# A change to a kernel

A Trainium2 kernel in raw Bass. Each change is traced through the code before it is run; then its result is given, and at the end why.

## The inputs

From the reference program:

~~~python
kernel_name = 'mk_adj_ffn_d1_adj_r2_81d2a6'
_drawn_inputs = setup_inputs
def setup_inputs(seed: int=0):
    np.random.seed(seed)
    _w = jnp.asarray
    def _rec_inputs():
        import jax
        import jax.numpy as jnp
        _gk = jax.random.key(seed)
        x = -0.0002928 + 1 * jax.random.normal(jax.random.fold_in(_gk, 1), (2048, 512), jnp.float32)
        _a = jax.random.bernoulli(jax.random.fold_in(_gk, 2), 0.000976562, (2048, 2048))
        _af = _a.astype(jnp.float32)
        adj = _af
        return (x, adj)
    x, adj = _rec_inputs()
    def _L0_gnn_setup():
        import jax, jax.numpy as jnp
        import numpy as np
        import math
        SENT_DIM = 512
        N_SENT = 2048
        key = jax.random.key(seed)
        ks = jax.random.split(key, 8)
        D = SENT_DIM
        s = 1.0 / math.sqrt(D)
        return {'sent_embed': jax.random.normal(ks[0], (N_SENT, D), dtype=jnp.float32), 'adj_tensor': jax.random.randint(ks[1], (N_SENT, N_SENT), 0, 2).astype(jnp.float32), 'W_q': jax.random.uniform(ks[2], (D, D), jnp.float32, -s, s), 'b_q': jax.random.uniform(ks[3], (D,), jnp.float32, -s, s), 'W_k': jax.random.uniform(ks[4], (D, D), jnp.float32, -s, s), 'b_k': jax.random.uniform(ks[5], (D,), jnp.float32, -s, s), 'W_v': jax.random.uniform(ks[6], (D, D), jnp.float32, -s, s), 'b_v': jax.random.uniform(ks[7], (D,), jnp.float32, -s, s)}
    _L0_gnn_all = _L0_gnn_setup()
    _L0_gnn_in = {k: v for k, v in _L0_gnn_all.items() if k in ('W_q', 'b_q', 'W_k', 'b_k', 'W_v', 'b_v')}
    del _L0_gnn_all
    def _L0_ffn_setup():
        import jax, jax.numpy as jnp
        import numpy as np
        B, S, D, E, K, F = (2, 1024, 512, 8, 2, 1024)
        def _swiglu(x, wg, wu, wd):
            return jax.nn.silu(x @ wg) * (x @ wu) @ wd
        key = jax.random.key(seed)
        ks = jax.random.split(key, 9)
        std = 0.02
        return {'X': jax.random.normal(ks[0], (B, S, D), jnp.float32), 'Wr': jax.random.normal(ks[1], (D, E), jnp.float32) * std, 'Wg_s': jax.random.normal(ks[2], (D, F), jnp.float32) * std, 'Wu_s': jax.random.normal(ks[3], (D, F), jnp.float32) * std, 'Wd_s': jax.random.normal(ks[4], (F, D), jnp.float32) * std, 'Wg': jax.random.normal(ks[5], (E, D, F), jnp.float32) * std, 'Wu': jax.random.normal(ks[6], (E, D, F), jnp.float32) * std, 'Wd': jax.random.normal(ks[7], (E, F, D), jnp.float32) * std}
    _L0_ffn_all = _L0_ffn_setup()
    _L0_ffn_in = {k: v for k, v in _L0_ffn_all.items() if k in ('Wr', 'Wg_s', 'Wu_s', 'Wd_s', 'Wg', 'Wu', 'Wd')}
    del _L0_ffn_all
    return {'x': x, 'adj': adj, 'L0_gnn_W_q': _L0_gnn_in['W_q'], 'L0_gnn_b_q': _L0_gnn_in['b_q'], 'L0_gnn_W_k': _L0_gnn_in['W_k'], 'L0_gnn_b_k': _L0_gnn_in['b_k'], 'L0_gnn_W_v': _L0_gnn_in['W_v'], 'L0_gnn_b_v': _L0_gnn_in['b_v'], 'L0_ffn_Wr': _L0_ffn_in['Wr'], 'L0_ffn_Wg_s': _L0_ffn_in['Wg_s'], 'L0_ffn_Wu_s': _L0_ffn_in['Wu_s'], 'L0_ffn_Wd_s': _L0_ffn_in['Wd_s'], 'L0_ffn_Wg': _L0_ffn_in['Wg'], 'L0_ffn_Wu': _L0_ffn_in['Wu'], 'L0_ffn_Wd': _L0_ffn_in['Wd']}
def setup_inputs(seed=0):
    import zlib
    import numpy as np
    out = dict(_drawn_inputs(seed))
    spreads = {}
    factors = {'L0_gnn_b_q': 30.586, 'L0_gnn_b_k': 64.0, 'L0_gnn_b_v': 3.156}
    for name, (base, spread) in spreads.items():
        noise = np.random.default_rng([zlib.crc32(name.encode()), seed]).standard_normal(out[name].shape)
        drawn = base * np.exp(spread * noise) if base else spread * noise
        out[name] = jnp.asarray(drawn.astype(out[name].dtype))
    for name, factor in factors.items():
        out[name] = (out[name] * factor).astype(out[name].dtype)
    return out
~~~

## The kernel

This version passes the check below. Parts that the changes do not touch are left out, as marked.

~~~python
from contextlib import ExitStack
import concourse.bass as bass
from concourse import mybir
F32 = mybir.dt.float32
F32R = mybir.dt.float32r
I32 = mybir.dt.int32
U32 = mybir.dt.uint32
ALU = mybir.AluOpType
ACT = mybir.ActivationFunctionType
AX = mybir.AxisListType.X
P = 128
LN_EPS = 1e-5
MASKED = -10000.0
def gnn_moe(nc, x, adj, w_q, b_q, w_k, b_k, w_v, b_v, w_r, wg_s, wu_s, wd_s, wg, wu, wd, out):
    T, D = x.shape
    E, _, F = wg.shape
    NT = T // P
    DC = D // P
# ... lines 19 to 23 left out
    MAX_TILES = NT + 2 * T // P + E
    SLOT_TILES = MAX_TILES + 2
    ROW = D + 2
    assert D == 512 and F == 1024 and E == 8 and NT == 16
    acc = nc.dram_tensor("acc", [T + P, D], F32, kind="Internal").ap()
    tokens = nc.dram_tensor("tokens", [T, ROW], F32, kind="Internal").ap()
    slots = nc.dram_tensor("slots", [(SLOT_TILES - NT) * P, ROW], F32, kind="Internal").ap()
    with ExitStack() as ctx:
        BASE = 16512
        def at(name, offset, shape, dtype=F32):
            return nc.alloc_sbuf_tensor_at(name, shape, dtype, offset=BASE + offset)
        K = 1024
        ctx.enter_context(nc.sbuf_tensor("arena", [P, 207 * K], mybir.dt.uint8))
        xnT = {"h": at("xnT_h", 0, [P, DC, T], F32R), "l": at("xnT_l", 32 * K, [P, DC, T], F32R)}
        v = {"h": at("v_h", 64 * K, [P, NT, D], F32R), "l": at("v_l", 96 * K, [P, NT, D], F32R)}
        A = {"h": at("A_h", 128 * K, [P, DC, D], F32R), "l": at("A_l", 136 * K, [P, DC, D], F32R)}
# ... lines 40 to 45 left out
        x_t = at("x_t", 188 * K, [P, 2, D])
        x1 = at("x1", 192 * K, [P, D])
        x2T = at("x2T", 194 * K, [P, DC, P])
        x2row = at("x2row", 196 * K, [P, ROW])
# ... lines 50 to 55 left out
        wvT = {"h": at("wvT_h", 144 * K, [P, DC, D], F32R), "l": at("wvT_l", 152 * K, [P, DC, D], F32R)}
        xn = at("xn", 184 * K, [P, 2, D])
        xT1 = {"h": at("xT1_h", 168 * K, [P, 2, DC, P], F32R), "l": at("xT1_l", 172 * K, [P, 2, DC, P], F32R)}
        v_f = at("v_f", 176 * K, [P, 2, D])
        bk_rep = at("bk_rep", 192 * K, [P, DC, P])
        bv_row = at("bv_row", 196 * K, [P, D])
# ... lines 62 to 67 stand in the diff
        e_x = at("e_x", 176 * K, [P, ROW])
        e_xT = {"h": at("e_xT_h", 179 * K, [P, DC, P], F32R), "l": at("e_xT_l", 181 * K, [P, DC, P], F32R)}
        hid = at("hid", 183 * K, [P, 2, 512])
        sil = at("sil", 187 * K, [P, 2, 512])
        hT = {"h": at("hT_h", 191 * K, [P, FC, P], F32R), "l": at("hT_l", 195 * K, [P, FC, P], F32R)}
# ... lines 73 to 75 left out
        def keep(name, shape, dtype=F32):
            n = 4
            for k in shape[1:]:
                n *= k
            t = at(name, small[0], shape, dtype)
            small[0] += -(-n // 32) * 32
            assert small[0] <= 207 * K
            return t
        ident = keep("ident", [P, P])
        before = keep("before", [P, P])
# ... lines 86 to 89 left out
        c2 = keep("c2", [P, DC, 2], F32R)
        c2_raw = keep("c2_raw", [P, DC])
        bb = keep("bb", [P, 1])
# ... lines 93 to 102 stand in the diff
        rden = keep("rden", [P, 1])
        lg = keep("lg", [P, E])
        tok = keep("tok", [P, NT], I32)
# ... lines 106 to 134 left out
        meta_next = keep("meta_next", [P, 2])
        meta = keep("meta", [P, 2])
        bank = [ctx.enter_context(nc.psum_tensor(f"bank{n}", [P, 512], F32)) for n in range(8)]
        sems = {}
        def sem(name):
            if name not in sems:
                sems[name] = ctx.enter_context(nc.semaphore(name))
            return sems[name]
        def wait(eng, name, value):
            if isinstance(value, int) and value <= 0:
                return
            eng.wait_ge(sem(name), value)
        def wait_apart(eng, name, value):
            wait(eng, name, value)
            if not isinstance(value, int):
                eng.sem_inc(sem(f"waits_{eng.engine.name}"), 1)
        def rows(a, t):
            return a[bass.ds(t * P, P), :]
        PASSES = (("h", "h"), ("h", "l"), ("l", "h"))
        def product(pe, o, lhs, rhs, chunks, first=True, last=True):
            n = 0
            for c in chunks:
                for a, b in PASSES:
                    n += 1
                    mm = pe.matmul(o, lhs(a, c), rhs(b, c), start=first and n == 1,
# ... lines 160 to 162 left out
        SPLIT_GU = 2 * DC
        SPLIT_DN = 4
        UNPLACED = 2
        EARLY = 12
        def queries_follow(j, b, nxt):
# ... lines 168 to 173 stand in the diff
            sp.dma_start(wq_raw[:], w_q.rearrange("(p c) n -> p c n", c=DC)).then_inc(sem("in_wq"), 16)
# ... lines 175 to 184 stand in the diff
                    load_x(2 * j + b, b)
            wait(sp, "ln1_done", NT)
            wait(sp, "wv_turned", DC)
            sp.dma_start(adj_t[:], rows(adj, 0)).then_inc(sem("adj_in"), 16)
            def attention_step(i, b, after):
                if not isinstance(i, int) or i < NT - 1:
                    wait(sp, "scored", 4 * i + 4)
                    sp.dma_start(adj_t[:], rows(adj, i + 1)).then_inc(sem("adj_in"), 16)
                if not isinstance(i, int) or i < NT:
                    wait(sp, "x1_done", i - 1)
                    sp.dma_start(x_t[:, b, :], rows(x, i)).then_inc(sem(f"xr_in{b}"), 16)
                if after:
                    wait(sp, "x1_done", i)
                    sp.dma_start(rows(acc, i - 1), x1[:]).then_inc(sem("x1_out"), 16)
                    wait(sp, "x2_done", i)
                    wait(sp, "x2meta", i)
                    sp.dma_start(rows(tokens, i - 1), x2row[:]).then_inc(sem("x2_out"), 16)
            attention_step(0, 0, False)
            attention_step(1, 1, True)
            with sp.Fori(1, NT // 2 - 1) as j:
# ... lines 205 to 221 stand in the diff
                load_send(k // 2, k)
            with sp.Fori(1, NT // 2) as j:
# ... lines 224 to 229 left out
            def load_gate_up(e, s):
                for m, w in enumerate((wg, wu)):
                    sp.dma_start(gu_raw[s][m][:], w[bass.ds(e, 1), :, :].rearrange("e (c p) f -> p (e c) f", p=P)).then_inc(sem(f"gu_in{s}"), 16)
            def load_down(e):
                wait(sp, "dn_l", SPLIT_DN * (e + 1))
                sp.dma_start(dn_raw[:], wd[bass.ds(e, 1), :, :].rearrange("e (c p) d -> p (e c) d", p=P)).then_inc(sem("dn_in"), 16)
            load_gate_up(0, 1)
            load_down(0)
            wait(sp, "up_done", NT)
# ... lines 239 to 248 left out
            wait(sp, "e_x_in", n_tiles * 16 + 32)
# ... lines 250 to 255 left out
        def _(pool):
            pool.memset(ident[:], 0.0).then_inc(sem("pz"), 1)
            pool.memset(before[:], 1.0).then_inc(sem("pz"), 1)
            pool.memset(ones[:], 1.0).then_inc(sem("consts"), 1)
            pool.memset(neg_half[:], -0.5).then_inc(sem("consts"), 1)
            pool.memset(base[:], 0.0).then_inc(sem("consts"), 1)
            pool.iota(iota8[:], pattern=[[1, E]], base=0, channel_multiplier=0,
                      allow_small_or_imprecise_dtypes=True).then_inc(sem("consts"), 1)
            pool.iota(tok[:], pattern=[[P, NT]], base=0, channel_multiplier=1).then_inc(sem("tok"), 1)
            pool.wait_ge(sem("pz"), 2)
            pool.affine_select(out=ident[:], in_=ident[:], compare_op=ALU.not_equal, fill=1.0, base=0,
                               pattern=[[-1, P]], channel_multiplier=1).then_inc(sem("consts"), 1)
            pool.affine_select(out=before[:], in_=before[:], compare_op=ALU.is_gt, fill=0.0, base=0,
# ... lines 269 to 281 stand in the diff
            pool.wait_ge(sem("pad"), 2)
            pool.dma_start(acc[T:T + P, :], padrow[:, 0:D]).then_inc(sem("pad_out"), 16)
            with pool.Fori(0, SLOT_TILES - NT) as t:
# ... lines 285 to 297 stand in the diff
                                        y[:], None, compute_op=ALU.add).then_inc(sem("added"), 16)
                pool.wait_ge(sem("added"), g * 16 + 16)
            pool.wait_ge(sem("pad_out"), 16 * (SLOT_TILES - NT + 1))
            with pool.Fori(0, UNPLACED) as g:
                add(g)
            pool.wait_ge(sem("table"), 1)
            with pool.Fori(0, NT // 2) as j:
                add(j + UNPLACED)
                for k in range(4):
# ... lines 307 to 309 left out
                    pool.tensor_copy(send[:, k, D:D + 1], routes[:, bass.ds(t, 1), 2 * E + 2 + k % 2]).then_inc(sem("addressed"), 1)
                    pool.tensor_copy(idx[:, k:k + 1], pos_i[:, k % 2, bass.ds(t, 1)]).then_inc(sem("addressed"), 1)
# ... lines 312 to 318 left out
        def _(pe):
            pe.wait_ge(sem("consts"), 6)
            pe.wait_ge(sem("in_wv"), 16)
            for c in range(DC):
                for o in range(DC):
                    mm = pe.transpose(bank[c][:, o * P:(o + 1) * P], wv_raw[:, o, c * P:(c + 1) * P], ident[:])
# ... lines 325 to 329 left out
            for c in range(2 * DC + 1):
                for o in range(DC):
                    lhs = (wk_raw[:, o, c * P:(c + 1) * P] if c < DC else
                           wq_raw[:, o, (c - DC) * P:(c - DC + 1) * P] if c < 2 * DC else bk_rep[:, o, :])
                    mm = pe.matmul(bank[5][:, 2 * c:2 * c + 2], lhs, bqk[:, :, o], start=o == 0, stop=o == DC - 1)
# ... lines 335 to 342 left out
            def before_attention(t, b, this, prev):
                if this:
                    wait(pe, "ln1_done", t + 1)
                    wait(pe, "xT1_l", t - 1)
                    for c in range(DC):
                        mm = pe.transpose(bank[b][:, c * P:(c + 1) * P], xn[:, b, c * P:(c + 1) * P], ident[:])
                    mm.then_inc(sem("xn_turned"), 1)
                if prev:
                    wait(pe, "xT1_l", t)
                    wait(pe, "v_f_done", t - 2)
                    product(pe, bank[3 - b][:], lambda a, c: xT1[a][:, 1 - b, c, :],
                            lambda b_, c: wvT[b_][:, c, :], range(DC)).then_inc(sem("v_ps"), 1)
                    wait(pe, "sq_done", t - 2)
                    for n in range(2 * DC):
                        mm = pe.matmul(bank[5 - b][:, 0:2], xT1["hl"[n // DC]][:, 1 - b, n % DC, :],
                                       c2[:, n % DC, :], start=n == 0, stop=n == 2 * DC - 1)
                    mm.then_inc(sem("sq_ps"), 1)
# ... lines 360 to 367 left out
            def queries(j, half):
                for c in range(2):
                    m = 2 * half + c
                    mm = product(pe, bank[7][:, c * 256:(c + 1) * 256], lambda a, d: A[a][:, d, m * P:(m + 1) * P],
                                 lambda b, d: xnT[b][:, d, bass.ds(j * 256, 256)], range(DC))
                mm.then_inc(sem("y_ps"), 1)
            def scores(i, b, n):
                wait(pe, "scored", 4 * (i - 1) + n + 1)
                product(pe, bank[n][:], lambda a, c: yT[a][:, c, b * P:(b + 1) * P],
                        lambda b_, c: xnT[b_][:, c, n * 512:(n + 1) * 512], range(DC)).then_inc(sem("scores"), 1)
            def turn(i, b, g):
                wait(pe, "exp_done", i + 1)
                wait(pe, "pT_l", 4 * i + g - 1)
                for c in range(4):
                    k = 4 * g + c
                    mm = pe.transpose(bank[4 + g % 2][:, c * P:(c + 1) * P], sc[:, b, k * P:(k + 1) * P], ident[:])
                mm.then_inc(sem("p_turned"), 1)
# ... lines 385 to 391 left out
            def attention_step(j, b, this=True, nxt=True, prev=True):
                i = 2 * j + b
                if nxt:
                    if b == 1:
                        wait(pe, "yT_l", 2 * j + 4)
                    scores(i + 1, 1 - b, 0)
                    scores(i + 1, 1 - b, 1)
                if this:
                    turn(i, b, 0)
                    turn(i, b, 1)
# ... lines 402 to 407 stand in the diff
                if nxt:
                    scores(i + 1, 1 - b, 2)
                if prev:
                    wait(pe, "x2T_done", i)
                    for c in range(DC):
                        mm = pe.matmul(bank[7][:, 0:E], x2T[:, c, :], w_r_sb[:, c, :], start=c == 0, stop=c == DC - 1)
                    mm.then_inc(sem("logits"), 1)
# ... lines 415 to 432 left out
                if prev:
                    wait(pe, "logits_read", i)
                    wait(pe, "picked", i)
                    if ahead:
# ... lines 437 to 442 stand in the diff
            pe.wait_ge(sem("sq_done"), NT)
            queries(0, 0)
# ... lines 445 to 447 left out
            for n in range(KB):
                scores(0, 0, n)
            attention_step(0, 0, prev=False)
            attention_step(0, 1)
            with pe.Fori(1, NT // 2 - 1) as j:
                attention_step(j, 0)
# ... lines 454 to 466 stand in the diff
                    n = 2 * f + m
                    return product(pe, bank[n][:], lambda a, c: e_xT[a][:, c, :],
                                   lambda b, c: (gu_h if b == "h" else gu_l)[s][m][:, c, f * 512:(f + 1) * 512], range(DC))
                def turn_hidden(f):
                    wait(pe, f"hid{f}", g + 1)
                    wait(pe, f"hT_l{f}", g)
                    for c in range(4):
                        mm = pe.transpose(bank[4 + f][:, c * P:(c + 1) * P], hid[:, f, c * P:(c + 1) * P], ident[:])
                    mm.then_inc(sem(f"h_turned{f}"), 1)
                def down(chunks):
                    return product(pe, bank[6][:], lambda a, c: hT[a][:, c, :],
                                   lambda b, c: (dn_h if b == "h" else dn_l)[:, c, :], chunks,
                                   first=chunks[0] == 0, last=chunks[-1] == FC - 1)
                wait(pe, "e_xT_l", g + 1)
                project(0, 0, "silu0").then_inc(sem("gate0"), 1)
                project(1, 0, "hid0").then_inc(sem("up0"), 1)
                project(0, 1, "silu1").then_inc(sem("gate1"), 1)
                turn_hidden(0)
                project(1, 1, "hid1").then_inc(sem("up_done"), 1)
                wait(pe, "hT_l0", g + 1)
                wait(pe, "y_done", g)
                wait(pe, "dn_l", downs)
                down(range(0, 2))
                turn_hidden(1)
                down(range(2, 4))
# ... lines 492 to 498 stand in the diff
                expert_tile(g, 0, SPLIT_DN)
            pe.wait_ge(sem("table"), 1)
            with pe.Fori(0, E // 2) as j:
                for k in range(2):
# ... lines 503 to 505 left out
                    wait_apart(pe, "gu_l", e * SPLIT_GU + 2 * SPLIT_GU)
# ... lines 507 to 509 left out
        def _(act):
            def copy(o, i, scale=None):
                return act.activation(o, i, ACT.Copy) if scale is None else act.activation(o, i, ACT.Copy, scale=scale)
            act.wait_ge(sem("in_wk"), 16)
            copy(wk["h"][:], wk_raw[:]).then_inc(sem("wqk_h"), 1)
            act.wait_ge(sem("in_wq"), 16)
            copy(wq["h"][:], wq_raw[:]).then_inc(sem("wqk_h"), 1)
            for c in range(DC):
                wait(act, "wv_turned", c + 1)
                copy(wvT["h"][:, c, :], bank[c][:]).then_inc(sem("wvT_h"), 1)
            for c in range(DC):
                wait(act, "A_ps", c + 1)
                copy(A["h"][:, c, :], bank[c][:]).then_inc(sem("A_h"), 1)
            act.wait_ge(sem("biases"), 1)
            act.wait_ge(sem("wqk_l"), 2)
            def before_attention(t, b, this, prev):
                if this:
                    wait(act, "xn_turned", t + 1)
                    wait(act, "sq_ps", t - 1)
                    wait(act, "xnT_h", t - 1)
                    wait(act, "xT1_l", t - 1)
                    copy(xT1["h"][:, b, :, :], bank[b][:].rearrange("p (c q) -> p c q", c=DC)).then_inc(sem("xT1_h"), 1)
                    wait(act, "xT1_h", t + 1)
                    copy(xnT["h"][:, :, bass.ds(t * P, P)], xT1["h"][:, b, :, :].bitcast(F32)).then_inc(sem("xnT_h"), 1)
                if prev:
                    wait(act, "v_f_done", t)
                    copy(v["h"][:, bass.ds(t - 1, 1), :], v_f[:, 1 - b:2 - b, :]).then_inc(sem("v_h"), 1)
            before_attention(0, 0, True, False)
            before_attention(1, 1, True, True)
            before_attention(2, 0, True, True)
            before_attention(3, 1, True, True)
            with act.Fori(2, NT // 2) as j:
# ... lines 542 to 547 stand in the diff
            def probabilities(i, b):
                wait(act, "nmx_done", i + 1)
                act.activation(sc[:, b, :], sc[:, b, :], ACT.Exp, bias=nmx[:, b:b + 1],
                               accum_out=den[:, b:b + 1]).then_inc(sem("exp_done"), 1)
            def group(i, g):
                n = 4 * i + g
                wait(act, "p_turned", n + 1)
                wait(act, "attended", n - 1)
                wait(act, "pT_l", n - 1)
                copy(pT["h"][:, g % 2, :], bank[4 + g % 2][:]).then_inc(sem("pT_h"), 1)
            def attention_step(j, b, this=True, nxt=True, prev=True):
                i = 2 * j + b
                if prev:
# ... lines 561 to 563 left out
                    wait(act, "x2_done", i - 1)
                    act.activation(x1[:], bank[6][:], ACT.Relu, scale=rden[:, 0:1]).then_inc(sem("relu_done"), 1)
# ... lines 566 to 591 left out
            attention_step(0, 0, prev=False)
            attention_step(0, 1)
            with act.Fori(1, NT // 2 - 1) as j:
                attention_step(j, 0)
# ... lines 596 to 625 stand in the diff
                    wait(act, f"hid{f}", g)
                    act.activation(sil[:, f, :], bank[2 * f][:], ACT.Silu).then_inc(sem(f"silu{f}"), 1)
                    if f == 0:
                        pieces(g, split, 0, 3)
                for f in range(2):
                    wait(act, f"h_turned{f}", g + 1)
                    wait(act, "down_done", g)
                    wait(act, f"hT_l{f}", g)
                    copy(hT["h"][:, 4 * f:4 * f + 4, :], bank[4 + f][:].rearrange("p (c q) -> p c q", c=4)
                         ).then_inc(sem(f"hT_h{f}"), 1)
                    if f == 0:
                        pieces(g, split, 3, 6)
                turned_rows(g + 1)
                wait(act, "meta_next", g + 2)
                act.dma_start(e_x[:], rows(source, row)).then_inc(sem("e_x_in"), 16)
                wait(act, "down_done", g + 1)
                wait(act, "meta", g + 1)
# ... lines 643 to 653 stand in the diff
            expert_tile(EARLY, tokens, EARLY + 2, (None, 1, 1))
            with act.Fori(EARLY + 1, NT - 2) as g:
                expert_tile(g, tokens, g + 2)
# ... lines 657 to 661 left out
            with act.Fori(0, E // 2) as j:
                for k in range(2):
                    e = 2 * j + k
                    first = act.value_load(table[0:1, bass.ds(e + 1, 1)], min_val=NT, max_val=MAX_TILES)
                    end = act.value_load(table[0:1, bass.ds(e + 2, 1)], min_val=NT, max_val=MAX_TILES)
# ... lines 667 to 677 stand in the diff
                dve.tensor_scalar(bk_rep[:, c, :], ones[:], bqk[:, 1, c:c + 1], None, ALU.mult).then_inc(sem("bk_rep"), 1)
            for n, (w, raw) in enumerate(((wk, wk_raw), (wq, wq_raw))):
                dve.wait_ge(sem("wqk_h"), n + 1)
                minus(w["l"][:], raw[:], w["h"][:]).then_inc(sem("wqk_l"), 1)
            for c in range(DC):
                dve.wait_ge(sem("wvT_h"), c + 1)
                minus(wvT["l"][:, c, :], bank[c][:], wvT["h"][:, c, :]).then_inc(sem("wvT_l"), 1)
# ... lines 685 to 690 left out
            dve.tensor_copy(c2[:, :, 0], c2_raw[:]).then_inc(sem("c2_done"), 1)
            dve.wait_ge(sem("c2_done"), 1)
            minus(c2[:, :, 1], c2_raw[:], c2[:, :, 0]).then_inc(sem("c2_done"), 1)
# ... lines 694 to 714 stand in the diff
                    minus(xT1["l"][:, b, :, :], bank[b][:].rearrange("p (c q) -> p c q", c=DC),
                          xT1["h"][:, b, :, :]).then_inc(sem("xT1_l"), 1)
                if prev:
                    wait(dve, "v_ps", t)
                    wait(dve, "v_h", t - 2)
                    wait(dve, "v_l", t - 2)
                    dve.tensor_tensor(v_f[:, 1 - b, :], bank[3 - b][:], bv_row[:], ALU.add).then_inc(sem("v_f_done"), 1)
                    wait(dve, "sq_ps", t)
                    wait(dve, "sq_done", t - 1)
                    dve.tensor_reduce(tsum[:], bank[5 - b][:, 0:2], AX, ALU.add).then_inc(sem("sq_sum"), 1)
                    wait(dve, "sq_sum", t)
                    dve.tensor_scalar(s_q[:, bass.ds(t - 1, 1)], tsum[:], bb[:, 0:1], SCALE, ALU.add,
                                      ALU.mult).then_inc(sem("sq_done"), 1)
# ... lines 728 to 741 stand in the diff
                wait(dve, "yT_l", n)
                for c in range(2):
                    m = 2 * half + c
                    ins = dve.tensor_scalar(y_f[:, c, :], bank[7][:, c * 256:(c + 1) * 256], c1[:, m:m + 1], SCALE,
                                            ALU.add, ALU.mult)
                ins.then_inc(sem("yT_f"), 1)
                wait(dve, "yT_h", n + 1)
                minus(yT["l"][:, 2 * half:2 * half + 2, :], y_f[:], yT["h"][:, 2 * half:2 * half + 2, :]).then_inc(sem("yT_l"), 1)
            def mask(i, b, n):
                wait(dve, "scores", 4 * i + n + 1)
                if n == 0:
                    wait(dve, "adj_in", i * 16 + 16)
                    wait(dve, "p_turned", 4 * (i - 1))
# ... lines 755 to 757 left out
            def fill_zeros(i, b, n):
# ... lines 759 to 761 left out
                dve.tensor_scalar(fill[:], part, 0.0, MASKED, ALU.is_equal, ALU.mult).then_inc(sem("zeros"), 1)
# ... lines 763 to 771 left out
            def group(i, g):
                n = 4 * i + g
                wait(dve, "pT_h", n + 1)
                minus(pT["l"][:, g % 2, :], bank[4 + g % 2][:], pT["h"][:, g % 2, :]).then_inc(sem("pT_l"), 1)
            ROUTER = 15
            def attention_step(j, b, this=True, nxt=True, prev=True):
                i = 2 * j + b
                if prev:
                    wait(dve, "exp_done", i)
                    wait(dve, "relu_done", i - 1)
                    dve.reciprocal(rden[:], den[:, 1 - b:2 - b]).then_inc(sem("rden_done"), 1)
                    wait(dve, "relu_done", i)
# ... lines 784 to 794 stand in the diff
                if this:
                    group(i, 0)
# ... lines 797 to 843 left out
                if prev:
# ... lines 845 to 852 left out
                    dve.tensor_copy(rsel[:], rank[:]).then_inc(sem("ranked"), 1)
# ... lines 854 to 860 left out
            attention_step(0, 0, prev=False)
            attention_step(0, 1)
            with dve.Fori(1, NT // 2 - 1) as j:
                attention_step(j, 0)
# ... lines 865 to 895 stand in the diff
                    wait(dve, "up0" if f == 0 else "up_done", g + 1)
                    wait(dve, f"h_turned{f}", g)
                    dve.tensor_tensor(hid[:, f, :], bank[2 * f + 1][:], sil[:, f, :], ALU.mult).then_inc(sem(f"hid{f}"), 1)
                    if f == 0:
                        wait(dve, "added", g * 16)
                        wait(dve, "y_done", g)
                        wait(dve, "meta_next", g + 1)
                        dve.tensor_copy(meta[:].bitcast(I32), meta_next[:].bitcast(I32)).then_inc(sem("meta"), 1)
                        pieces(g, split, 0, 2)
                        hidden(g, 0)
                        pieces(g, split, 2, 3)
                pieces(g, split, 3, 4)
                hidden(g, 1)
                turned_rows(g + 1)
                pieces(g, split, 4, SPLIT_GU)
# ... lines 911 to 919 left out
            def place_picks():
# ... lines 921 to 934 left out
                then(dve.tensor_scalar(off[:], bnd[:, 1:E + 1], float(P), -float(P * NT), ALU.mult, ALU.add))
                for k in range(2):
                    for e in range(E):
                        then(dve.tensor_scalar(place[:, :, e], routes[:, :, k * E + e], off[:, e:e + 1], None, ALU.mult))
                    then(dve.tensor_reduce(where[:], place[:], AX, ALU.add))
# ... lines 940 to 948 stand in the diff
            with dve.Fori(UNPLACED, EARLY) as g:
                expert_tile(g)
            expert_tile(EARLY, (None, 1, 1))
            with dve.Fori(EARLY + 1, NT) as g:
                expert_tile(g)
            with dve.Fori(0, E // 2) as j:
                for k in range(2):
# ... lines 956 to 958 left out
                    when = dve.value_load(table[0:1, bass.ds(e + 16, 1)], min_val=0, max_val=MAX_TILES)
# ... lines 960 to 983 left out
~~~

## The check

Each version is built for the chip and then run in the instruction-level simulator with its race detector on. The run must end, and the outputs must be finite and agree with the reference within bounds. A version can fail by a data race, a semaphore race, a deadlock, NaN or inf, wrong values, a read of memory that it has not written, or a refusal by the build. The simulator fills memory that was never written with NaN and refuses most reads of bytes that still belong to an earlier tile.

## Change 1, to the kernel above

~~~diff
--- before.py
+++ after.py
@@ -62,6 +62,7 @@
         gu_h = [[at(f"gu{s}{m}_h", 64 * K * s + 32 * K * m, [P, DC, F], F32R) for m in range(2)] for s in range(2)]
         gu_l = [[at(f"gu{s}{m}_l", 64 * K * s + 32 * K * m + 16 * K, [P, DC, F], F32R) for m in range(2)] for s in range(2)]
         gu_raw = [[at(f"gu{s}{m}_raw", 64 * K * s + 32 * K * m + 16 * K, [P, DC, F]) for m in range(2)] for s in range(2)]
+        gate_s_raw = at("gate_s_raw", 128 * K, [P, DC, F])
         dn_h = at("dn_h", 128 * K, [P, FC, D], F32R)
         dn_l = at("dn_l", 144 * K, [P, FC, D], F32R)
         dn_raw = at("dn_raw", 160 * K, [P, FC, D])
@@ -93,10 +94,10 @@
         s_q = keep("s_q", [P, NT])
         iota8 = keep("iota8", [P, E])
         stat = keep("stat", [P, 6])
-        mv = keep("mv", [P, 2])
-        var_e = keep("var_e", [P, 1])
+        mv = keep("mv", [P, 2, 2])
+        var_e = keep("var_e", [P, 2])
         neg_half = keep("neg_half", [P, 1])
-        rstd = keep("rstd", [P, 1])
+        rstd = keep("rstd", [P, 2])
         mx4 = keep("mx4", [P, KB])
         nmx = keep("nmx", [P, 2])
         den = keep("den", [P, 2])
@@ -168,6 +169,10 @@
             return nxt and b == 0 and (not isinstance(j, int) or j + 1 < NT // 2)
         @block.sync
         def _(sp):
+            def load_x(t, b):
+                sp.dma_start(x_t[:, b, :], rows(x, t)).then_inc(sem(f"x_in{b}"), 16)
+            load_x(0, 0)
+            load_x(1, 1)
             sp.dma_start(bqk[:, 0, :], b_q.rearrange("(p c) -> p c", c=DC)).then_inc(sem("in_b"), 16)
             sp.dma_start(bqk[:, 1, :], b_k.rearrange("(p c) -> p c", c=DC)).then_inc(sem("in_b"), 16)
             sp.dma_start(wk_raw[:], w_k.rearrange("(p c) n -> p c n", c=DC)).then_inc(sem("in_wk"), 16)
@@ -175,10 +180,6 @@
             sp.dma_start(wv_raw[:], w_v.rearrange("(c p) n -> p c n", p=P)).then_inc(sem("in_wv"), 16)
             sp.dma_start(bv_row[:], b_v.rearrange("(a n) -> a n", a=1).broadcast_to([P, D])).then_inc(sem("in_bv"), 16)
             sp.dma_start(w_r_sb[:], w_r.rearrange("(c p) e -> p c e", p=P)).then_inc(sem("in_wr"), 16)
-            def load_x(t, b):
-                sp.dma_start(x_t[:, b, :], rows(x, t)).then_inc(sem(f"x_in{b}"), 16)
-            load_x(0, 0)
-            load_x(1, 1)
             with sp.Fori(1, NT // 2) as j:
                 for b in range(2):
                     wait(sp, "ln1_done", 2 * j + b - 1)
@@ -205,17 +206,19 @@
                 attention_step(2 * j, 0, True)
                 attention_step(2 * j + 1, 1, True)
             attention_step(NT - 2, 0, True)
+            wait(sp, "y_ps", NT)
+            sp.dma_start(gate_s_raw[:], wg_s.rearrange("(c p) f -> p c f", p=P)).then_inc(sem("gate_s_in"), 16)
             attention_step(NT - 1, 1, True)
             wait(sp, "scores", 4 * NT)
-            for m, w in enumerate((wg_s, wu_s)):
-                sp.dma_start(gu_raw[0][m][:], w.rearrange("(c p) f -> p c f", p=P)).then_inc(sem("gu_in0"), 16)
+            sp.dma_start(gu_raw[0][1][:], wu_s.rearrange("(c p) f -> p c f", p=P)).then_inc(sem("gu_in0"), 16)
+            wait(sp, "p_turned", 4 * NT)
+            sp.dma_start(e_x[:], rows(tokens, 0)).then_inc(sem("e_x_in"), 16)
             attention_step(NT, 0, True)
             wait(sp, "ranked", NT)
             wait(sp, "x1_out", 16 * NT)
             wait(sp, "x2_out", 16 * NT)
             sp.wait_ge(sem("pad_out"), 16 * (SLOT_TILES - NT + 1))
             sp.dma_start(dn_raw[:], wd_s.rearrange("(c p) d -> p c d", p=P)).then_inc(sem("dn_in"), 16)
-            sp.dma_start(e_x[:], rows(tokens, 0)).then_inc(sem("e_x_in"), 16)
             def load_send(t, k):
                 sp.dma_start(send[:, k, :], rows(tokens, t)).then_inc(sem(f"send_in{k}"), 16)
             for k in range(4):
@@ -269,13 +272,21 @@
                                pattern=[[1, P]], channel_multiplier=-1).then_inc(sem("consts"), 1)
             pool.memset(padrow[:, 0:D + 1], 0.0).then_inc(sem("pad"), 1)
             pool.iota(padrow[:, D + 1:ROW].bitcast(I32), pattern=[[0, 1]], base=T, channel_multiplier=1).then_inc(sem("pad"), 1)
-            def power(n):
+            def power(n, b):
                 wait(pool, "var", n)
-                pool.tensor_tensor(rstd[:], var_e[:], neg_half[:], ALU.pow).then_inc(sem("rstd"), 1)
-            with pool.Fori(0, NT // 2) as j:
+                pool.tensor_tensor(rstd[:, b:b + 1], var_e[:, b:b + 1], neg_half[:], ALU.pow).then_inc(sem("rstd"), 1)
+            pool.wait_ge(sem("consts"), 6)
+            power(1, 0)
+            power(2, 1)
+            with pool.Fori(0, NT // 2 - 1) as j:
                 for b in range(2):
                     t = 2 * j + b
-                    power(t + 1)
+                    pool.wait_ge(sem("xT1_l"), t + 1)
+                    pool.tensor_copy(xnT["l"][:, :, bass.ds(t * P, P)],
+                                     xT1["l"][:, b, :, :].bitcast(F32)).then_inc(sem("xnT_l"), 1)
+                    power(t + 3, b)
+            for t in range(NT - 2, NT):
+                for b in [t % 2]:
                     pool.wait_ge(sem("xT1_l"), t + 1)
                     pool.tensor_copy(xnT["l"][:, :, bass.ds(t * P, P)],
                                      xT1["l"][:, b, :, :].bitcast(F32)).then_inc(sem("xnT_l"), 1)
@@ -285,13 +296,15 @@
                 pool.dma_start(rows(slots, t), padrow[:]).then_inc(sem("pad_out"), 16)
             pool.wait_ge(sem("tok"), 1)
             pool.memset(x2row[:, D:D + 1], 1.0).then_inc(sem("x2_weight"), 1)
-            def label(t):
+            def label(t, b):
                 wait(pool, "x2_out", t * 16)
                 pool.tensor_copy(x2row[:, D + 1:ROW].bitcast(I32), tok[:, bass.ds(t, 1)]).then_inc(sem("x2meta"), 1)
-                power(NT + t + 1)
-            label(0)
-            with pool.Fori(1, NT) as t:
-                label(t)
+                power(NT + t + 1, b)
+            label(0, 0)
+            label(1, 1)
+            with pool.Fori(1, NT // 2) as j:
+                label(2 * j, 0)
+                label(2 * j + 1, 1)
             def add(g):
                 wait_apart(pool, "y_done", g + 1)
                 pool.indirect_dma_start(acc, bass.IndirectOffsetOnAxis(ap=meta[:, 1:2].bitcast(I32), axis=0),
@@ -402,6 +415,8 @@
                 if prev:
                     wait(pe, "x2_done", i)
                     wait(pe, "ranked", i - 1)
+                    if not this:
+                        wait(pe, "e_xT_l", 1)
                     for c in range(DC):
                         mm = pe.transpose(bank[7][:, c * P:(c + 1) * P], x2row[:, c * P:(c + 1) * P], ident[:])
                     mm.then_inc(sem("x2_turned"), 1)
@@ -437,6 +452,12 @@
                         wait(pe, "yT_f", 2 * j + 4)
                     pe.matmul(bank[7][:, 0:E], before[:], both[:], start=True, stop=True)
                     pe.matmul(bank[7][:, E:2 * E], ones[:], both[:], start=True, stop=True).then_inc(sem("counted"), 1)
+            def turn_rows(g):
+                wait(pe, "e_x_in", g * 16 + 16)
+                wait(pe, "e_xT_l", g)
+                for c in range(DC):
+                    mm = pe.transpose(bank[7][:, c * P:(c + 1) * P], e_x[:, c * P:(c + 1) * P], ident[:])
+                mm.then_inc(sem("x_turned"), 1)
             pe.wait_ge(sem("xnT_h"), NT)
             pe.wait_ge(sem("xnT_l"), NT)
             pe.wait_ge(sem("v_l"), NT)
@@ -454,13 +475,9 @@
                 attention_step(j, 1)
             attention_step(NT // 2 - 1, 0)
             attention_step(NT // 2 - 1, 1, nxt=False)
+            wait(pe, "ranked", NT - 1)
+            turn_rows(0)
             attention_step(NT // 2, 0, this=False, nxt=False)
-            def turn_rows(g):
-                wait(pe, "e_x_in", g * 16 + 16)
-                wait(pe, "e_xT_l", g)
-                for c in range(DC):
-                    mm = pe.transpose(bank[7][:, c * P:(c + 1) * P], e_x[:, c * P:(c + 1) * P], ident[:])
-                mm.then_inc(sem("x_turned"), 1)
             def expert_tile(g, s, downs):
                 def project(m, f, read):
                     wait(pe, read, g)
@@ -492,7 +509,6 @@
                 turn_rows(g + 1)
                 wait(pe, "hT_l1", g + 1)
                 down(range(4, FC)).then_inc(sem("down_done"), 1)
-            turn_rows(0)
             pe.wait_ge(sem("gu_l"), SPLIT_GU)
             expert_tile(0, 0, SPLIT_DN)
             with pe.Fori(1, NT) as g:
@@ -542,6 +558,28 @@
                 before_attention(2 * j, 0, True, True)
                 before_attention(2 * j + 1, 1, True, True)
             before_attention(NT, 0, False, True)
+            def pieces(g, split, n, m):
+                if split is None:
+                    return
+                when, s, filling = split
+                if when is not None:
+                    with act.If(g == when):
+                        pieces(g, (None, s, filling), n, m)
+                    return
+                shared = isinstance(filling, int) and filling == 0
+                if n == 0 and shared:
+                    wait(act, "gate_s_in", 16)
+                    wait(act, "scores", 4 * NT)
+                else:
+                    wait(act, f"gu_in{s}", filling * 32 + (16 if s == 0 else 0))
+                for k in range(n, m):
+                    raw = gate_s_raw if shared and k < DC else gu_raw[s][k // DC]
+                    copy(gu_h[s][k // DC][:, k % DC, :], raw[:, k % DC, :]).then_inc(sem("gu_h"), 1)
+            def turned_rows(g):
+                wait(act, "x_turned", g + 1)
+                wait(act, "up_done", g)
+                wait(act, "e_xT_l", g)
+                copy(e_xT["h"][:], bank[7][:].rearrange("p (c q) -> p c q", c=DC)).then_inc(sem("e_xT_h"), 1)
             def queries(n, half):
                 wait(act, "yT_f", n + 1)
                 copy(yT["h"][:, 2 * half:2 * half + 2, :], y_f[:]).then_inc(sem("yT_h"), 1)
@@ -596,30 +634,17 @@
                 attention_step(j, 1)
             attention_step(NT // 2 - 1, 0)
             attention_step(NT // 2 - 1, 1, nxt=False)
+            pieces(0, (None, 0, 0), 0, DC)
+            turned_rows(0)
+            wait(act, "meta_next", 1)
+            act.dma_start(e_x[:], rows(tokens, 1)).then_inc(sem("e_x_in"), 16)
             attention_step(NT // 2, 0, this=False, nxt=False)
-            def pieces(g, split, n, m):
-                if split is None:
-                    return
-                when, s, filling = split
-                if when is not None:
-                    with act.If(g == when):
-                        pieces(g, (None, s, filling), n, m)
-                    return
-                if n == 0:
-                    wait(act, f"gu_in{s}", filling * 32)
-                for k in range(n, m):
-                    copy(gu_h[s][k // DC][:, k % DC, :], gu_raw[s][k // DC][:, k % DC, :]).then_inc(sem("gu_h"), 1)
             def split_down(stage, first):
                 wait(act, "dn_in", stage * 16 + 16)
                 wait(act, "down_done", first)
                 for c in range(SPLIT_DN):
                     k = FC // SPLIT_DN
                     copy(dn_h[:, c * k:(c + 1) * k, :], dn_raw[:, c * k:(c + 1) * k, :]).then_inc(sem("dn_h"), 1)
-            def turned_rows(g):
-                wait(act, "x_turned", g + 1)
-                wait(act, "up_done", g)
-                wait(act, "e_xT_l", g)
-                copy(e_xT["h"][:], bank[7][:].rearrange("p (c q) -> p c q", c=DC)).then_inc(sem("e_xT_h"), 1)
             def expert_tile(g, source, row, split=None):
                 for f in range(2):
                     wait(act, f"gate{f}", g + 1)
@@ -643,11 +668,8 @@
                 wait(act, "added", g * 16)
                 copy(y[:], bank[6][:], scale=meta[:, 0:1]).then_inc(sem("y_done"), 1)
                 pieces(g, split, 6, SPLIT_GU)
-            pieces(0, (None, 0, 1), 0, SPLIT_GU)
+            pieces(0, (None, 0, 0), DC, SPLIT_GU)
             split_down(0, 0)
-            turned_rows(0)
-            wait(act, "meta_next", 1)
-            act.dma_start(e_x[:], rows(tokens, 1)).then_inc(sem("e_x_in"), 16)
             expert_tile(0, tokens, 2)
             with act.Fori(1, EARLY) as g:
                 expert_tile(g, tokens, g + 2)
@@ -667,11 +689,30 @@
                     when = act.value_load(table[0:1, bass.ds(e + 16, 1)], min_val=0, max_val=MAX_TILES)
                     split_down(e + 1, first)
                     with act.Fori(first, end) as g:
-                        expert_tile(g, slots, g + 2 - NT, (when, k, j + 2))
+                        expert_tile(g, slots, g + 2 - NT, (when, k, j + 1 + k))
         @block.vector
         def _(dve):
             def minus(o, a, b):
                 return dve.tensor_tensor(o, a, b.bitcast(F32), ALU.subtract)
+            def statistics(a, n, b):
+                dve.bn_stats(stat[:], a).then_inc(sem("stat"), 1)
+                wait_apart(dve, "stat", n)
+                dve.bn_aggr(mv[:, b, :], stat[:]).then_inc(sem("mean_var"), 1)
+                wait(dve, "mean_var", n)
+                dve.tensor_scalar(var_e[:, b:b + 1], mv[:, b, 1:2], LN_EPS, None, ALU.add).then_inc(sem("var"), 1)
+            def normalise(o, a, n, b):
+                wait(dve, "rstd", n)
+                return dve.tensor_scalar(o, a, mv[:, b, 0:1], rstd[:, b:b + 1], ALU.subtract, ALU.mult)
+            def measure(t, b, j):
+                dve.wait_ge(sem(f"x_in{b}"), j * 16 + 16)
+                wait(dve, "ln1_done", t - 1)
+                statistics(x_t[:, b, :], t + 1, b)
+            def layer_norm(t, b):
+                wait(dve, "xn_turned", t - 1)
+                normalise(xn[:, b, :], x_t[:, b, :], t + 1, b).then_inc(sem("ln1_done"), 1)
+            measure(0, 0, 0)
+            measure(1, 1, 0)
+            layer_norm(0, 0)
             dve.wait_ge(sem("consts"), 6)
             dve.wait_ge(sem("in_b"), 32)
             for c in range(DC):
@@ -694,21 +735,11 @@
             for c in range(DC):
                 dve.wait_ge(sem("A_h"), c + 1)
                 minus(A["l"][:, c, :], bank[c][:], A["h"][:, c, :]).then_inc(sem("A_done"), 1)
-            def statistics(a, n):
-                dve.bn_stats(stat[:], a).then_inc(sem("stat"), 1)
-                wait_apart(dve, "stat", n)
-                dve.bn_aggr(mv[:], stat[:]).then_inc(sem("mean_var"), 1)
-                dve.wait_ge(sem("mean_var"), n)
-                dve.tensor_scalar(var_e[:], mv[:, 1:2], LN_EPS, None, ALU.add).then_inc(sem("var"), 1)
-                dve.wait_ge(sem("rstd"), n)
             dve.wait_ge(sem("in_bv"), 16)
-            def before_attention(t, b, this, prev, j):
-                if this:
-                    dve.wait_ge(sem(f"x_in{b}"), j * 16 + 16)
-                    wait(dve, "xn_turned", t - 1)
-                    statistics(x_t[:, b, :], t + 1)
-                    dve.tensor_scalar(xn[:, b, :], x_t[:, b, :], mv[:, 0:1], rstd[:, 0:1], ALU.subtract,
-                                      ALU.mult).then_inc(sem("ln1_done"), 1)
+            def before_attention(t, b, this, prev, j, further=True):
+                if this:
+                    if further or b == 0:
+                        layer_norm(t + 1, 1 - b)
                     wait(dve, "xT1_h", t + 1)
                     wait(dve, "xnT_l", t - 1)
                     wait(dve, "sq_ps", t - 1)
@@ -728,14 +759,37 @@
                     wait(dve, "v_h", t)
                     minus(v["l"][:, bass.ds(t - 1, 1), :], v_f[:, 1 - b:2 - b, :],
                           v["h"][:, bass.ds(t - 1, 1), :]).then_inc(sem("v_l"), 1)
+                if further:
+                    measure(t + 2, b, j + 1)
             before_attention(0, 0, True, False, 0)
             before_attention(1, 1, True, True, 0)
             before_attention(2, 0, True, True, 1)
             before_attention(3, 1, True, True, 1)
-            with dve.Fori(2, NT // 2) as j:
+            with dve.Fori(2, NT // 2 - 1) as j:
                 before_attention(2 * j, 0, True, True, j)
                 before_attention(2 * j + 1, 1, True, True, j)
-            before_attention(NT, 0, False, True, NT // 2)
+            before_attention(NT - 2, 0, True, True, NT // 2 - 1, False)
+            before_attention(NT - 1, 1, True, True, NT // 2 - 1, False)
+            before_attention(NT, 0, False, True, NT // 2, False)
+            def pieces(g, split, n, m):
+                if split is None:
+                    return
+                when, s, stage = split
+                if when is not None:
+                    with dve.If(g == when):
+                        pieces(g, (None, s, stage), n, m)
+                    return
+                for k in range(n, m):
+                    wait(dve, "gu_h", stage * SPLIT_GU + k + 1)
+                    raw = gate_s_raw if isinstance(stage, int) and stage == 0 and k < DC else gu_raw[s][k // DC]
+                    minus(gu_l[s][k // DC][:, k % DC, :], raw[:, k % DC, :],
+                          gu_h[s][k // DC][:, k % DC, :]).then_inc(sem("gu_l"), 1)
+            def turned_rows(g):
+                wait(dve, "e_x_in", g * 16 + 16)
+                wait(dve, "meta", g)
+                dve.tensor_copy(meta_next[:].bitcast(I32), e_x[:, D:ROW].bitcast(I32)).then_inc(sem("meta_next"), 1)
+                wait(dve, "e_xT_h", g + 1)
+                minus(e_xT["l"][:], bank[7][:].rearrange("p (c q) -> p c q", c=DC), e_xT["h"][:]).then_inc(sem("e_xT_l"), 1)
             def queries(n, half):
                 wait(dve, "y_ps", n + 1)
                 wait(dve, "yT_h", n)
@@ -784,11 +838,10 @@
                     dve.wait_ge(sem(f"xr_in{1 - b}"), (j + b) * 16)
                     dve.tensor_tensor(x1[:], x1[:], x_t[:, 1 - b, :], ALU.add).then_inc(sem("x1_done"), 1)
                     wait(dve, "x1_done", i)
-                    statistics(x1[:], NT + i)
+                    statistics(x1[:], NT + i, 1 - b)
                     wait(dve, "x2_out", 16 * (i - 1))
                     wait(dve, "x2_turned", i - 1)
-                    dve.tensor_scalar(x2row[:, 0:D], x1[:], mv[:, 0:1], rstd[:, 0:1], ALU.subtract,
-                                      ALU.mult).then_inc(sem("x2_done"), 1)
+                    normalise(x2row[:, 0:D], x1[:], NT + i, 1 - b).then_inc(sem("x2_done"), 1)
                 if nxt:
                     mask(i + 1, 1 - b, 0)
                     mask(i + 1, 1 - b, 1)
@@ -865,31 +918,15 @@
                 attention_step(j, 1)
             attention_step(NT // 2 - 1, 0)
             attention_step(NT // 2 - 1, 1, nxt=False)
+            pieces(0, (None, 0, 0), 0, DC)
+            turned_rows(0)
             attention_step(NT // 2, 0, this=False, nxt=False)
-            def pieces(g, split, n, m):
-                if split is None:
-                    return
-                when, s, stage = split
-                if when is not None:
-                    with dve.If(g == when):
-                        pieces(g, (None, s, stage), n, m)
-                    return
-                for k in range(n, m):
-                    wait(dve, "gu_h", stage * SPLIT_GU + k + 1)
-                    minus(gu_l[s][k // DC][:, k % DC, :], gu_raw[s][k // DC][:, k % DC, :],
-                          gu_h[s][k // DC][:, k % DC, :]).then_inc(sem("gu_l"), 1)
             def split_down(stage):
                 for c in range(SPLIT_DN):
                     k = FC // SPLIT_DN
                     wait(dve, "dn_h", stage * SPLIT_DN + c + 1)
                     minus(dn_l[:, c * k:(c + 1) * k, :], dn_raw[:, c * k:(c + 1) * k, :],
                           dn_h[:, c * k:(c + 1) * k, :]).then_inc(sem("dn_l"), 1)
-            def turned_rows(g):
-                wait(dve, "e_x_in", g * 16 + 16)
-                wait(dve, "meta", g)
-                dve.tensor_copy(meta_next[:].bitcast(I32), e_x[:, D:ROW].bitcast(I32)).then_inc(sem("meta_next"), 1)
-                wait(dve, "e_xT_h", g + 1)
-                minus(e_xT["l"][:], bank[7][:].rearrange("p (c q) -> p c q", c=DC), e_xT["h"][:]).then_inc(sem("e_xT_l"), 1)
             def expert_tile(g, split=None):
                 for f in range(2):
                     wait(dve, f"silu{f}", g + 1)
@@ -940,9 +977,8 @@
                     then(dve.tensor_tensor(wherek[:], where[:], routes[:, :, 2 * E + k], ALU.add))
                     then(dve.tensor_copy(pos_i[:, k, :], wherek[:]))
                 dve.tensor_copy(bnd[:, 0:1], bnd[:, 0:1]).then_inc(sem("table"), 1)
-            pieces(0, (None, 0, 0), 0, SPLIT_GU)
+            pieces(0, (None, 0, 0), DC, SPLIT_GU)
             split_down(0)
-            turned_rows(0)
             for g in range(UNPLACED):
                 expert_tile(g)
             place_picks()
~~~

### Trace

1. The hunks, in order.
 - Arena: new `gate_s_raw` at 128K, [P, 4, 1024] fp32, 16 KiB per partition, so 128K–144K.
 - `mv`, `var_e`, `rstd` gain a second half.
 - sp: `load_x(0,0)`, `load_x(1,1)` move to the front. `gate_s_raw` is loaded after `y_ps >= NT`; `e_x` after `p_turned >= 64`; `gu_in0` loses one 16.
 - pool: `power(n, b)`; two are issued ahead; `label` takes a half.
 - pe: `turn_rows(0)` moves before the last attention step, whose transposes gain a wait on `e_xT_l`.
 - act: `pieces` and `turned_rows` move up; the `gu_in` thresholds change.
 - dve: `measure`/`layer_norm` split and are pipelined; `pieces`/`turned_rows` move.

2. Space. `mv` goes from 8 to 16 bytes, `var_e` and `rstd` from 4 to 8. `keep` rounds each to 32, so the small area is unchanged.

3. `gate_s_raw` bytes. 128K–144K is `A_h` and `A_l`, later `dn_h`. Who reads A last? `queries`, on PE. Each call increments `y_ps` once at its last matmul. There are NT/2 column blocks of 256 and two halves, hence 16 = NT calls. `y_ps >= 16` means that the last matmul on A has completed, and matmuls complete in program order per the Trainium skill's TensorE page. The DMA is then ordered after the A reads. When is `queries(7, 1)` issued? In step (6, b=0), `queries_follow` holds for j+1 < 8, so inside attention steps 12. sp waits after `attention_step(NT-2, 0, True)`, whose waits include `scored` 60, `x1_done` 14, `x2_done` 14 and `x2meta` 14. All these precede or need no later sp work; no cycle.
 The next writer of the bytes is `split_down(0,0)` on act into `dn_h`, after act's `pieces(0,..., DC, 8)`. DVE reads `gate_s_raw` in `pieces(0,(None,0,0),0,DC)`. Does act order `dn_h` writes after those DVE reads? Act runs `turned_rows(0)`, then `wait(act, "meta_next", 1)`. DVE increments `meta_next` after its four `minus` instructions in queue order. Issue order alone is not completion, though DVE then waits `e_xT_h`. Also `split_down(0,0)` waits `dn_in 16`, and that DMA follows sp waits `ranked NT`, `x2_out 16*NT`, which come from DVE work in `attention_step(NT//2, 0)`, after the pieces. That work waits on PE's `x2_turned` and more. Whether a DVE completion is implied by a later DVE completion: the skill calls VectorE's queue strict FIFO, and its pipeline drains between ops. This closes.

4. Is `wvT_h` at 144K or anything else reaching into 128K–144K? Printed: A_h 128–136, A_l 136–144, wvT from 144K. No overlap.

5. `gu_h[0][0]` is at 0–16K and `gu_l[0][0]` at 16–32K, where `xnT_h` lies (0–32K). Act `pieces(0,...,0,DC)` writes gu_h[0][0] after `wait(act, "scores", 4 * NT)`: the last scores matmul has completed, so `xnT_h` is free. Previously the raw load sat in 16K–32K behind the same wait. DVE writes gu_l[0][0] after `gu_h` k+1, which follows it. `xnT_l` at 32–64K holds gu[0][1], loaded to 48–64K after `scores` 64; `gu_h[0][1]` at 32–48K is written by later pieces. Does `scores` cover `queries`, which also read xnT? They are earlier on PE. Closed.

6. `e_x` early at 176K–178K+8. ROW = 514 floats, 2056 bytes. What lives there during attention? `v_f` is finished, but unprinted names (lines 40–45 and 50–55) do too, perhaps `sc`, `pT` or `adj_t`. sp waits `p_turned >= 64`, meaning all transposes of `sc` are done; that suits `sc` ending there. `e_xT` at 179–183K is written by act `turned_rows(0)` and DVE. Act has already done its last group there. If `pT` were in that range, its PE readers would need `attended`; those lines are unseen. PE `turn_rows(0)` follows attention_step(15) in order, and act waits `x_turned 1`, which completes after all earlier PE matmuls, so e_xT writes come after every pT read. For `e_x` itself (176–178K), only sc or similar fits the chosen wait. `hid` itself is not written until the expert tiles.

7. The row data: `rows(tokens, 0)` is read now before `x2_out 16*NT`. Row block 0 was written in `attention_step(1,1,True)` by DMA with `x2_out`. Is its completion ordered before the e_x read? The DVE `x2_done` for i waits `x2_out >= 16*(i-1)`, and sp's step 15 waits `x2_done 15`, hence `x2_out >= 14*16`. At most 15 stores had been issued at that time and step i is issued only after `x2_done i`, which follows `x2_out` 16*(i-1); so the stores are one at a time and store 0 is done. The act load of `rows(tokens, 1)` after `meta_next 1`: store 1 landed likewise. sp issued e_x after step 15, and act's wait on `meta_next` descends from it through `e_x_in`. Closed.

8. `e_x_in` increments: sp 16, then act's. Act's second is issued after `meta_next >= 1` and `turned_rows` on act after `x_turned 1`, so e_x is free: PE read via `x_turned`, DVE read via `meta_next`. Good.

9. bank[7]. PE `turn_rows(0)` writes bank 7 after `ranked, NT-1` = 15. In attention_step(15), prev part processes tile 14: `logits`, `counted` and their readers; `ranked` 15 comes after. DVE increments `ranked` once per prev, 15 by the end of step 15. Does `ranked` cover the last read of the `counted` bank? `dve.tensor_copy(rsel[:], rank[:])` derives from rank; the passing code used `wait(pe, "ranked", i - 1)` before bank 7 transposes, the same meaning. Then act and DVE read bank 7, DVE `e_xT_l 1`; the step-16 transposes wait `e_xT_l 1`. In step 16 `wait(pe,"x2_done",16)` too. Act read completes before `e_xT_h`, which DVE's subtract awaits. Good. The next use, `turn_rows(1)` in tile 0, was formerly after `turn_rows(0)`; now bank 7 was used in step 16 by logits/counted between. Who orders `turn_rows(1)` after DVE's final reads of `counted`? PE `turn_rows(1)` waits `e_x_in 32`, `e_xT_l 1`. But tile 0's `hT_l0`, `hid` waits are on DVE after step 16 in FIFO, and `dn_l` comes after `ranked NT` through sp. Closed.

10. Deadlock through order. DVE after step 15: `pieces` waits gu_h 1..4; act needs `gate_s_in 16` and `scores 64`: both available. DVE `turned_rows(0)` waits `e_x_in 16`: sp needs `p_turned 64` and to pass `attention_step(15,1)`: `x1_done 15`, `x2_done 15`, `x2meta 15`. `x1_done` 15 and `x2_done` 15 come from DVE step 15, `x2meta` 15 from Pool's `label`. Then `e_xT_h` from act, act from `x_turned`, PE from `ranked 15`. No cycle. Act step 16 holds Relu after `turned_rows(0)`; its bank 6 `attended` is already produced. sp's `load` order: `gu_raw[0][1]` needs `scores` 64; fine. pool's label for tile 15 waits `x2_out 15*16`, `var 32`.

11. `gu_in0` counts. Now only one 16 for the shared load. Later expert loads into s=0 add 32 each: after n of them, 16+32n. s=0 threshold `filling*32+16`: filling 0 gives 16, the last k=0 filling j+1: 48, 80... Expert 0 weights are first loaded to s=1 by `load_gate_up(0,1)`. For k=0, s=0, filling j+1, gives 32(j+1)+16: correct. For k=1, s=1, filling j+2: expert 0 was filling 1 → 32, the next 64: correct. `expert_tile(EARLY, ..., (None, 1, 1))` gives 32. `isinstance(filling,int)` for EARLY is 1, not 0; for `j + 1 + k` an expression. In the shared second call n = DC waits `gu_in0 >= 16`. Elsewhere the removed `if n == 0` merely repeats waits. Inside `act.If` a wait at each piece is a repeated met wait; but could the expression threshold in Fori be met by differing increments? Two DMAs of one slot share the semaphore as before, and full count is awaited.

12. DVE stage for shared stays (0,0), raw chosen alike; in loops `stage` unseen but nonzero or an expression. For EARLY it is 1.

13. Layer norm. `measure(0)`: stat → bn_aggr → var 1; `measure(1)` rewrites `stat` after mean_var 1? `bn_stats` of n=2 follows `wait(dve,"mean_var",1)` of n=1: ordered. mv[:,1] half separate. Pool `power(1,0)` after `consts 6` and `var 1`. neg_half memset is ordered by consts. `layer_norm(0,0)` waits `rstd 1`. Does DVE wait before `consts 6`? No conflict; Pool increments consts first. x_t slots at 188K–192K: x loaded earlier, before weights; does anything in lines 50–55 overlay x_t? The loads were formerly concurrent with the weights already, since no wait separated them. xn at 184–188K is now written at `layer_norm(0)` before A is computed! Formerly xn was written after `A_done`. What occupies 184–188K: weights wk/wq raw, `wk["l"]`? Names at lines 50–55 are unseen. Known: wvT 144–160, xT1 168–176, v_f 176–180. [P,DC,D] fp32 is 8 KiB each: wk_raw, wq_raw, wv_raw, and wk/wq h and l, 56 KiB. wk/wq h and l are 32 KiB of it; the v area (64–128K) is free then and holds them. No printed line puts any at 184K.

14. Middle: `before_attention(t)` first does `layer_norm(t+1, 1-b)`: waits `xn_turned t`, rstd t+2. xn half 1-b was used by tile t-1: `xn_turned >= t` counts tiles 0..t-1. Good. Then `measure(t+2, b, j+1)` waits x_in{b}, `ln1_done t+1`: mv[b], var_e[b] were last read for tile t, whose normalise is `ln1_done` t+1: good. Pool read of var_e for t finished by `rstd t+1`. x_in reuse: sp waits `ln1_done 2j+b-1`, tile t-2 normalised; j+1 times 16. Pool `power(t+3,b)` writes rstd[b], needs var t+3, which follows ln1_done. Pool loop: t 0..13 gives power up to 16. DVE measure(t+2) occurs after xT1_l t+1; Pool copy precedes power. PE `transposes` for t need ln1_done t+1. No cycle. Last: `before_attention(14,...,False)` runs layer_norm(15,1); 15 runs none. Measures: 0,1, then t+2 for t=0..13: 16 in all.
 Bank/PE: xn for t+1 early while transposing t in the other half: fine.

15. Attention statistics: NT+i with half 1-b, i=1: b=1, half 0; `label(0,0)` powers n=17 half 0. i=2: b=0, half 1; label(1,1). Matches. mv half 0 at i=1: prior reader was tile 14, done. `stat` fresh: mean_var awaited. var_e WAR with pool: two steps back, with rstd waited. `wait_apart` increments `waits_` for expressions only; counts are consistent by design. `wait(dve,"mean_var",n)` with n expression is plain as before, same increment.

16. Forecast: no fault traced to a failure. The riskiest new access is `e_x` written early at 176K, ordered by `wait(sp, "p_turned", 4 * NT)`; next `gate_s_raw` over A, closed by `wait(sp, "y_ps", NT)`. The unseen layout lines leave some doubt, but a pass is expected.

Verdict before the run: it passes the check (chance of passing: 77 in 100).

### Result

The version passed the check.

## Why change 1 passed

A near version failed with a data race:

~~~text
RaceCondition: Single-core race (core 0)
READ(neg_half_122) without proper synchronization with prior op WRITE(neg_half_122) which is Pool instruction #8, but this READ is only synchronized with Pool instructions through #6.
Prior Instruction I-458 :  PL Memset out=[dt.float32@neg_half_122_set:[[1, 128], [1, 1]]] mode=Const constant=3204448256  update:S[consts]++1
Current Instruction I-470 :  PL TensorTensor wait:S[var]>=1 out=[dt.float32@rstd_123_set:[[2, 128], [1, 1]]] in=[dt.float32@var_e_121_set:[[2, 128], [1, 1]], dt.float32@neg_half_122_set:[[1, 128], [1, 1]]] op=AluOpType.pow  update:S[rstd]++1
~~~

From that version to this one:

~~~diff
--- before.py
+++ after.py
@@ -276,4 +276,5 @@
                 wait(pool, "var", n)
                 pool.tensor_tensor(rstd[:, b:b + 1], var_e[:, b:b + 1], neg_half[:], ALU.pow).then_inc(sem("rstd"), 1)
+            pool.wait_ge(sem("consts"), 6)
             power(1, 0)
             power(2, 1)
~~~

In the kernel before the change, Pool's `power` needed no wait for `neg_half`. DVE ran `dve.wait_ge(sem("consts"), 6)` before its first `statistics`, so `var >= 1` already implied that Pool's constants were complete.

The change moves `measure(0, 0, 0)` and `measure(1, 1, 0)` ahead of that DVE wait. The first two increments of `var` then say nothing about `neg_half`. The new `pool.wait_ge(sem("consts"), 6)` before `power(1, 0)` restores the order. Its six increments come from `ones`, `neg_half`, `base`, `iota8` and the two `affine_select` calls.

The near version lacks only that line. Its message names this pair: memset I-458 writes `neg_half` and increments `consts`. I-470 reads it after `wait:S[var]>=1` alone, and is "only synchronized with Pool instructions through #6" while the write is #8. The deciding rule comes from the message: an earlier place on the Pool queue does not count as synchronisation. The Trainium skill's GPSIMD page says that consecutive Pool instructions are no barrier between cores, but its stale read is of partitions that a different core wrote, while here both instructions cover all 128 partitions. What the near version would do on a chip was not run.

The early `gate_s_raw` load is held by `wait(sp, "y_ps", NT)`, and the `e_x` load by `wait(sp, "p_turned", 4 * NT)`.

The trace in hindsight. Step 13 decided it: "neg_half memset is ordered by consts" names the pair in the near version's message and the line that orders it. It did not say that DVE's own `consts` wait had covered this read before the move, and step 16 ranked the `e_x` load as riskier.



Steps 6 and 13 rested on left-out layout lines: what else lay at 176K, and the guess that the area of `v` "holds them". Step 3 rested partly on DVE queue order for the `gate_s_raw` reads before `dn_h`. Step 12 left the loop's `stage` unseen. The pass settles these doubts for the simulator only.

To carry over. When work on one engine moves ahead of a wait, list every other engine that relied on that wait through a later semaphore, and check that each is still ordered, by a wait or an explicit drain of its own or through another chain of waits, including a Pool instruction reading what an earlier Pool instruction wrote.
